# A change to a kernel

A Trainium2 kernel in raw Bass. Each change is traced through the code before it is run; then its result is given, and at the end why.

## The kernel

This version passes the check below. Parts that the changes do not touch are left out, as marked.

~~~python
import math
from contextlib import ExitStack
import numpy as np
import concourse.bass as bass
from concourse import mybir
F32 = mybir.dt.float32
F32R = mybir.dt.float32r
I32 = mybir.dt.int32
BF16 = mybir.dt.bfloat16
ALU = mybir.AluOpType
ACT = mybir.ActivationFunctionType
P = 128
B, S, D, DC = 16, 256, 256, 512
TILES = B * S // P
TS = S // P
DK = D // P
FK = DC // P
GROUP = 512
GT = GROUP // P
# ... lines 20 to 25 left out
LANES = 4
# ... lines 27 to 52 left out
def need(eng, sem, count):
    if isinstance(count, int) and count <= 0:
        return
    eng.wait_ge(sem, count)
def need_alone(eng, sem, count, passed):
    if isinstance(count, int):
        return need(eng, sem, count)
    eng.wait_ge(sem, count)
    eng.sem_inc(passed, 1)
def over_pairs(eng, n, body):
    body(0, 0)
    body(1, 1)
    with eng.Fori(1, n // 2 - 1) as i:
        body(2 * i, 0)
        body(2 * i + 1, 1)
    body(n - 2, 0)
    body(n - 1, 1)
def beyond(b, n):
    return isinstance(b, int) and b >= n
def is_last(b, n):
    return isinstance(b, int) and b == n - 1
def is_first(b):
    return isinstance(b, int) and b == 0
def build(nc, x, ctx_in, lens, mask, g_xattn, g_ffn, w_in, b_in, g_res, g_init,
          cn_w1, cn_b1, cn_w2, cn_b2, cn_w3, cn_b3, cn_w4, cn_b4,
          gc_w1, gc_b1, gc_w2, gc_b2, gc_w3, gc_b3, adaptive_range,
          w_src, b_src, w_tgt, b_tgt, w_out, b_out, u1, v1, b1, u2, v2, b2, out):
    x_dram = x.rearrange("b (k p) d -> b p k d", p=P)
    ctx_dram = ctx_in.rearrange("b (k p) d -> b p k d", p=P)
    out_dram = out.rearrange("(n c) (k p) d -> n p c k d", c=GROUP // S, p=P)
    with ExitStack() as whole:
        def sb(name, shape, dt=F32, stack=whole):
            return stack.enter_context(nc.sbuf_tensor(name, shape, dt))
        def sem(name):
            return whole.enter_context(nc.semaphore(name))
        bank = [whole.enter_context(nc.psum_tensor(f"bank{i}", [P, 512], F32)) for i in range(8)]
        x_sb = sb("x_sb", [P, TILES, D])
        mu = sb("mu", [P, TILES])
        rstd = sb("rstd", [P, TILES])
        ident = sb("ident", [P, P])
        ones_bf = sb("ones_bf", [P, P], BF16)
        q1_col = sb("q1_col", [P, TS])
        lag_floor = sb("lag_floor", [P, TS])
        neg_half = sb("neg_half", [P, 2 * TS])
        sgn = sb("sgn", [P, 1])
        gates = sb("gates", [P, 4])
        gates_raw = sb("gates_raw", [P, 4])
        mask_b = sb("mask_b", [P, B, S])
        mask_col = sb("mask_col", [P, B, TS])
        gres_col = sb("gres_col", [P, DK])
        bout_b = sb("bout_b", [P, D])
        b2_b = sb("b2_b", [P, D])
        bv_b = sb("bv_b", [P, D])
        arange = sb("arange", [P, 1])
        k_tt = sb("k_tt", [P, 1])
        k_gt = sb("k_gt", [P, 1])
        k_one = sb("k_one", [P, 1])
        wsrcT = sb("wsrcT", [P, FK, 2 * D])
        wtgtT = sb("wtgtT", [P, DK, D])
        woutT = sb("woutT", [P, 2 * DK, D])
        bk_col = sb("bk_col", [P, DK])
        bq_col = sb("bq_col", [P, DK])
        u1_sb = sb("u1_sb", [P, DK, 2 * RANK])
        v1_sb = sb("v1_sb", [P, F // P, P])
# ... lines 117 to 122 stand in the diff
        n_st = sb("n_st", [P, TS, 6])
        n_mv = [sb(f"n_mv{s}", [P, TS, 2]) for s in range(2)]
        n_tmp = [sb(f"n_tmp{s}", [P, TS]) for s in range(2)]
# ... lines 126 to 136 stand in the diff
            a_z = [sb(f"a_z{s}", [P, TS, S], F32, st) for s in range(2)]
            a_e = [sb(f"a_e{s}", [P, TS, S], F32, st) for s in range(2)]
            a_mT = [sb(f"a_mT{s}", [P, TS, S], F32, st) for s in range(2)]
            winT = sb("winT", [P, DK, D], F32, st)
            ginit_b = sb("ginit_b", [P, D], F32, st)
            bin_b = sb("bin_b", [P, D], F32, st)
            patches_b = sb("patches_b", [P, B, S], F32, st)
            ones_row = sb("ones_row", [B, S], F32, st)
            iota_row = sb("iota_row", [P, S], F32, st)
            lens_i = sb("lens_i", [B, S], I32, st)
            lens_f = sb("lens_f", [B, S], F32, st)
            bound = sb("bound", [B, S], F32, st)
            wrap = sb("wrap", [B, S], F32, st)
            boundT = sb("boundT", [P, TS, B], F32, st)
            hit = [[sb(f"hit{s}{j}", [P, S], BF16, st) for j in range(TS)] for s in range(2)]
            bmask = [sb(f"bmask{s}", [P, S], F32, st) for s in range(2)]
            ones_full = sb("ones_full", [P, S], F32, st)
            win_raw = sb("win_raw", [P, DK, D], F32, st)
            wsrc_raw = sb("wsrc_raw", [P, FK, DC], F32, st)
            wtgt_raw = sb("wtgt_raw", [P, DK, D], F32, st)
            wout_raw = sb("wout_raw", [P, DK, 2 * D], F32, st)
        with ExitStack() as st:
            b_o = [sb(f"b_o{g}", [P, DK, GROUP], F32, st) for g in range(LANES)]
            b_h1 = [sb(f"b_h1{g}", [P, DK, GROUP], F32, st) for g in range(LANES)]
            b_h2 = [sb(f"b_h2{s}", [P, GROUP], F32, st) for s in range(2)]
            b_h3 = [sb(f"b_h3{s}", [D // 4, GROUP], F32, st) for s in range(2)]
# ... lines 163 to 169 stand in the diff
            cw4_col = sb("cw4_col", [D // 4, 1], F32, st)
            cw4 = sb("cw4", [D // 4, P], F32, st)
            cb1 = sb("cb1", [P, DK], F32, st)
            cb2 = sb("cb2", [P, 1], F32, st)
            cb3 = sb("cb3", [D // 4, 1], F32, st)
            cb4 = sb("cb4", [P, 1], F32, st)
            gw1 = sb("gw1", [P, DK, D // 2], F32, st)
            gw2 = sb("gw2", [P, D // 4], F32, st)
            gw3_col = sb("gw3_col", [D // 4, 1], F32, st)
            gw3 = sb("gw3", [D // 4, P], F32, st)
# ... lines 180 to 185 stand in the diff
            b_gt = sb("b_gt", [P, 2 * LANES], F32, st)
            b_kb = sb("b_kb", [P, 2 * LANES], F32, st)
        with ExitStack() as st:
            c_s = [sb(f"c_s{h}", [P, TS, QH, S], F32, st) for h in range(2)]
            c_p = [sb(f"c_p{h}", [P, TS, QH, S], F32, st) for h in range(2)]
            c_pT = [sb(f"c_pT{h}", [P, QH, TS * S], F32, st) for h in range(2)]
            c_xnT = [sb(f"c_xnT{s}", [P, DK, S], F32, st) for s in range(2)]
            c_upT = [sb(f"c_upT{s}", [P, DK, S], F32, st) for s in range(2)]
            c_neg = [sb(f"c_neg{s}", [P, S], F32, st) for s in range(2)]
            c_stack = [None, sb("c_stack1", [3 * HD, 2, QH, DK, S], F32R, st)]
            c_stack[0] = sb("c_stack0", [3 * HD, 2, QH, DK, S], F32R, st)
            c_ctx = [sb(f"c_ctx{s}", [P, TS, DC], F32, st) for s in range(2)]
            c_ctxT = [sb(f"c_ctxT{s}", [P, FK, S], F32, st) for s in range(2)]
            c_xn = [sb(f"c_xn{s}", [P, TS, D], F32, st) for s in range(2)]
            c_xnTq = sb("c_xnTq", [P, DK, S], F32, st)
            c_kT = sb("c_kT", [P, DK, S], F32, st)
            c_qT = sb("c_qT", [P, DK, S], F32, st)
            c_parts = sb("c_parts", [P, PARTS, DK, S], F32R, st)
            c_v = [sb(f"c_v{s}", [P, TS, D], F32, st) for s in range(2)]
            c_mx = [sb(f"c_mx{h}", [P, TS, QH], F32, st) for h in range(2)]
            c_nmx = [sb(f"c_nmx{h}", [P, TS, QH], F32, st) for h in range(2)]
            c_sum = [sb(f"c_sum{h}", [P, TS, QH], F32, st) for h in range(2)]
            c_inv = [sb(f"c_inv{h}", [P, TS, QH], F32, st) for h in range(2)]
        with ExitStack() as st:
            sb("c_last", [P, 18 * KB + KB // 2], F32, st)
            d_xn = [sb(f"d_xn{s}", [P, GT, D], F32, st) for s in range(2)]
            d_xnT = [sb(f"d_xnT{s}", [P, DK, GROUP], F32, st) for s in range(2)]
            d_pT = [sb(f"d_pT{s}", [P, GROUP], F32R, st) for s in range(2)]
            v1_hi = sb("v1_hi", [P, F // P, P], F32R, st)
            v1_lo = sb("v1_lo", [P, F // P, P], F32R, st)
            d_h = [sb(f"d_h{s}", [P, 2, GROUP], F32, st) for s in range(2)]
            d_qT = [sb(f"d_qT{s}", [P, GROUP], F32, st) for s in range(2)]
        s_lens, s_wa, s_wb, s_wc, s_wd = (sem(n) for n in ("lens_in", "weights_a_in", "weights_b_in",
                                                           "weights_c_in", "weights_d_in"))
        s_zero, s_const, s_vconst = sem("ident_zeroed"), sem("pool_consts"), sem("dve_consts")
        s_bchain, s_boundT_ps, s_boundT = sem("bound_chain"), sem("boundT_in_psum"), sem("boundT_copied")
        s_hit, s_cnt, s_end, s_patch = (sem("hits_ready"), sem("hit_counts_in_psum"), sem("ends_ready"),
                                        sem("patches_ready"))
        s_winT_ps, s_winT = sem("w_inT_in_psum"), sem("w_inT_ready")
        s_wT_ps, s_wT = sem("weightT_in_psum"), sem("weightT_copied")
        s_gate, s_scaled = sem("gates_ready"), sem("weights_scaled")
        s_passed = sem("waits_passed")
        s_x0_in, s_x_in = sem("first_x_in"), sem("rest_of_x_in")
        a_ctx_in = [sem(f"a_ctx_in{s}") for s in range(2)]
        a_bn, a_stat, a_ssqd, a_pre, a_scale = (sem("a_" + n) for n in (
            "bn_stats", "moments_ready", "square_sums_ready", "scale_chain", "scales_ready"))
        a_xs_ok, a_xsT_ps, a_xsT_ok, a_u_ok = (sem("a_" + n) for n in (
            "xs_ready", "xsT_in_psum", "xsT_copied", "u_ready"))
        a_z_ok, a_e_ok, a_mT_ok, a_out_ps, a_xb, a_x1 = (sem("a_" + n) for n in (
            "lag_ready", "decay_ready", "mix_ready", "out_in_psum", "bias_added", "x_updated"))
        a_nbn, a_nstat, a_npre, a_next = (sem("a_" + n) for n in (
            "next_bn", "next_moments", "next_chain", "next_stats_ready"))
        b_xn_ok, b_xT_ps, b_o_ok = sem("b_xn_ready"), sem("b_xnT_in_psum"), sem("b_state_ready")
        b_ps = [sem(f"b_layer{i}_in_psum") for i in range(1, 5)]
        b_ok = [sem(f"b_layer{i}_ready") for i in range(1, 5)]
        b_gps, b_gok, b_kbok = sem("b_global_in_psum"), sem("b_global_ready"), sem("b_offset_ready")
        b_mid, b_upd = sem("b_update_chain"), sem("b_cycle_done")
        b_back, b_x2 = sem("b_result_in_psum"), sem("b_x_updated")
        b_nbn, b_nstat, b_npre, b_next = (sem("b_" + n) for n in (
            "next_bn", "next_moments", "next_chain", "next_stats_ready"))
        c_ctx_in = [sem(f"c_ctx_in{s}") for s in range(2)]
# ... lines 247 to 260 left out
        s_v1, d_phi = sem("v1_parts_ready"), sem("d_lowrank_high_ready")
        d_xn_ok, d_xT_ps, d_xT_ok, d_p_ps, d_p_ok, d_h_ps, d_h_ok = (sem("d_" + n) for n in (
            "xn_ready", "xnT_in_psum", "xnT_copied", "lowrank_in_psum", "lowrank_copied",
            "hidden_in_psum", "hidden_ready"))
        d_q_ps, d_q_ok, d_y_ps, d_y_ok, d_xb, d_stored = (sem("d_" + n) for n in (
            "second_lowrank_in_psum", "second_lowrank_copied", "out_in_psum", "x_updated",
            "bias_added", "stored"))
        def column(v):
            return v.rearrange("(c p) -> p c", p=P)
        def row_on_all(v):
            return v.partition_broadcast(P)
        loads_a = [
            (win_raw[:], w_in.rearrange("(c p) e -> p c e", p=P)),
            (gres_col[:], column(g_res)), (ginit_b[:], row_on_all(g_init[0:D])),
            (bin_b[:], row_on_all(b_in)), (gates_raw[:, 0:4:2], row_on_all(g_xattn)),
            (gates_raw[:, 1:4:2], row_on_all(g_ffn)), (bout_b[:], row_on_all(b_out)),
            (b2_b[:], row_on_all(b2)), (bv_b[:], row_on_all(b_src[D:2 * D])),
        ]
        loads_c = [
            (wsrc_raw[:], w_src.rearrange("(c p) f -> p c f", p=P)),
            (wtgt_raw[:], w_tgt.rearrange("(c p) f -> p c f", p=P)),
            (wout_raw[:], w_out.rearrange("(c p) f -> p c f", p=P)),
            (bk_col[:], column(b_src[0:D])), (bq_col[:], column(b_tgt)),
            (mask_b[:], mask.partition_broadcast(P)),
            (mask_col[:], mask.rearrange("b (k p) -> p b k", p=P)),
        ]
        loads_b = [
            (cw1[:], cn_w1.rearrange("(c p) e -> p c e", p=P)),
            (cw2[:], cn_w2.rearrange("(c p) e -> p c e", p=P)), (cw3[:], cn_w3),
            (cw4_col[:], cn_w4), (cb1[:], column(cn_b1)), (cb2[:], column(cn_b2)),
            (cb3[:], cn_b3.rearrange("(p c) -> p c", c=1)), (cb4[:], row_on_all(cn_b4)),
            (gw1[:], gc_w1.rearrange("(c p) e -> p c e", p=P)), (gw2[:], gc_w2),
            (gw3_col[:], gc_w3), (gb1[:], column(gc_b1)),
            (gb2[:], gc_b2.rearrange("(p c) -> p c", c=1)), (gb3[:], row_on_all(gc_b3)),
            (arange[:], row_on_all(adaptive_range)),
        ]
        loads_d = [
            (u1_sb[:, :, 0:RANK], u1.rearrange("(c p) r -> p c r", p=P)),
            (u1_sb[:, :, RANK:2 * RANK], u1.rearrange("(c p) r -> p c r", p=P)),
            (v1_sb[0:RANK], v1.rearrange("r (c f) -> r c f", f=P)),
            (v1_sb[RANK:2 * RANK], v1.rearrange("r (c f) -> r c f", f=P)),
            (b1_col[:], column(b1)), (u2_sb[:], u2.rearrange("(c p) r -> p c r", p=P)),
            (v2_sb[0:RANK, :], v2), (v2_sb[RANK:2 * RANK, :], v2),
        ]
        weight_turns = ([(wsrc_raw, o, f, wsrcT) for f in range(FK) for o in range(FK)]
                        + [(wtgt_raw, o, f, wtgtT) for f in range(DK) for o in range(DK)]
                        + [(wout_raw, o, f, woutT) for f in range(2 * DK) for o in range(DK)])
        WT_BANKS = len(weight_turns) // 4
        def scores_free(eng, b, hg):
            n = QH // 2 * (2 * b + hg)
            need(eng, c_pT_act, n)
            need(eng, c_pT_dve, n)
        block = whole.enter_context(nc.Block())
        @block.sync
        def _(sp):
            sp.dma_start(lens_i[:], lens).then_inc(s_lens, 16)
            for dst, src in loads_a:
                sp.dma_start(dst, src, allow_slow_non_contiguous=True).then_inc(s_wa, 16)
            sp.dma_start(a_ctx[0][:], ctx_dram[0]).then_inc(a_ctx_in[0], 16)
            sp.dma_start(a_ctx[1][:], ctx_dram[1]).then_inc(a_ctx_in[1], 16)
            def load_x(q):
                return sp.dma_start(
# ... lines 323 to 346 stand in the diff
            def stream_c(b, s):
                need(sp, c_ctxT_ps, 2 * (b - 1))
                sp.dma_start(c_ctx[s][:], ctx_dram[b]).then_inc(c_ctx_in[s], 16)
            def stack_c(b, s):
                if isinstance(b, int) and b == 1:
                    sp.wait_ge(b_nstat, NG)
                need_alone(sp, c_k_split, 2 * b + 2, s_passed)
                need_alone(sp, c_qlo_ok, b + 1, s_passed)
                need_alone(sp, c_s_ps, 2 * (b - 1), s_passed)
                for c, (first, step) in enumerate(((Q_HI, K_HI - Q_HI), (Q_LO, K_HI - Q_LO), (Q_HI, K_LO - Q_HI))):
                    for j in range(QH):
                        sp.dma_start(
                            c_stack[s][c * HD:(c + 1) * HD, :, j, :, :].rearrange("p a g t -> p a (g t)").bitcast(F32),
                            c_parts[j * HD:(j + 1) * HD, first:first + step + 1:step, :, :]
                            .rearrange("p a g t -> p a (g t)").bitcast(F32)).then_inc(c_stack_in, 16)
            def body_stack(b, s):
                stack_c(b, s)
                if not beyond(b + 2, B):
                    stream_c(b + 2, s)
            stream_c(0, 0)
            stream_c(1, 1)
            over_pairs(sp, B, body_stack)
            def store(n, s):
                need(sp, d_y_ok, 2 * (n + 1))
                sp.dma_start(out_dram[n], x_sb[:, bass.ds(GT * n, GT), :]
                             .rearrange("p (c k) d -> p c k d", k=TS)).then_inc(d_stored, 16)
            over_pairs(sp, NG, store)
            sp.wait_ge(d_stored, 16 * NG)
        @block.gpsimd
        def _(pool):
            nc.gpsimd.memset(ident[:], 0.0).then_inc(s_zero, 1)
            pool.wait_ge(s_zero, 1)
            nc.gpsimd.affine_select(out=ident[:], in_=ident[:], compare_op=ALU.not_equal, fill=1.0,
                                    base=0, pattern=[[-1, P]], channel_multiplier=1).then_inc(s_const, 1)
            nc.gpsimd.iota(iota_row[:], pattern=[[1, S]], base=0, channel_multiplier=0,
                           allow_small_or_imprecise_dtypes=True).then_inc(s_const, 1)
            nc.gpsimd.iota(q1_col[:], pattern=[[P, TS]], base=1, channel_multiplier=1,
                           allow_small_or_imprecise_dtypes=True).then_inc(s_const, 1)
            nc.gpsimd.memset(lag_floor[:], -1.0).then_inc(s_zero, 1)
            pool.wait_ge(s_zero, 2)
            nc.gpsimd.memset(lag_floor[0:1, 0:1], 0.0).then_inc(s_const, 1)
            nc.gpsimd.memset(neg_half[:], -0.5).then_inc(s_const, 1)
            pool.wait_ge(s_const, 5)
            def next_stats(b, s, tiles, mv, tmp, nstat, npre, nnext, count):
                need_alone(pool, nstat, count, s_passed)
                nc.gpsimd.tensor_scalar(tmp[:], mv[:, :, 1], LN_EPS, None, ALU.add).then_inc(npre, 1)
                nc.gpsimd.tensor_copy(mu[:, bass.ds(tiles * b, tiles)], mv[:, :, 0]).then_inc(nnext, 1)
                need(pool, npre, count)
                nc.gpsimd.tensor_tensor(rstd[:, bass.ds(tiles * b, tiles)], tmp[:],
                                        neg_half[:, 0:tiles], ALU.pow).then_inc(nnext, 1)
            def scales_a(b, s):
                need(pool, a_stat, b + 1)
                need(pool, a_xs_ok, b - 1)
                need_alone(pool, a_u_ok, b - 1, s_passed)
                nc.gpsimd.tensor_scalar(a_tmp[s][:, 0:TS], a_mv[s][:, :, 1], 1.0 + RMS_EPS,
                                        RMS_EPS * LN_EPS, ALU.mult, ALU.add).then_inc(a_pre, 1)
                need_alone(pool, a_ssqd, b + 1, s_passed)
                nc.gpsimd.tensor_scalar(a_tmp[s][:, TS:2 * TS], a_ssq[s][:], 1.0 / DC, RMS_EPS,
                                        ALU.mult, ALU.add).then_inc(a_pre, 1)
                need(pool, a_pre, 2 * b + 2)
                nc.gpsimd.tensor_tensor(a_scl[s][:], a_tmp[s][:], neg_half[:], ALU.pow).then_inc(a_scale, 1)
# ... lines 408 to 416 left out
            def body_a(b, s):
# ... lines 418 to 421 left out
                if not is_last(b, B):
# ... lines 423 to 425 left out
            def stats_b(n):
                next_stats(n, n % LANES, GT, b_mv[n % LANES], b_tmp[n % LANES], b_nstat, b_npre, b_next, n + 1)
# ... lines 428 to 441 left out
            def split_q(b):
                need(pool, c_qhi_ok, b + 1)
                nc.gpsimd.tensor_tensor(c_parts[:, Q_LO, :, :], c_qT[:], c_parts[:, Q_HI, :, :].bitcast(F32),
                                        ALU.subtract).then_inc(c_qlo_ok, 1)
            def body_c(b, s):
                if not is_last(b, B):
                    split_k(b + 1)
                    split_q(b + 1)
                    bias_c(b + 1)
                if not is_first(b):
                    next_stats(b - 1, 1 - s, TS, n_mv[1 - s], n_tmp[1 - s], c_nstat, c_npre, c_next, b)
            split_q(0)
            split_k(0)
            bias_c(0)
            stats_b(NG - 2)
            stats_b(NG - 1)
            over_pairs(pool, B, body_c)
            next_stats(B - 1, 1, TS, n_mv[1], n_tmp[1], c_nstat, c_npre, c_next, B)
            def bias_d(n, s):
                need(pool, d_xn_ok, n + 1)
                xb = x_sb[:, bass.ds(GT * n, GT), :]
                nc.gpsimd.tensor_tensor(xb, xb, b2_b[:].unsqueeze(1).to_broadcast([P, GT, D]),
                                        ALU.add).then_inc(d_xb, 1)
            over_pairs(pool, NG, bias_d)
        @block.scalar
        def _(act):
            def ends(b, s):
                need(act, s_cnt, b + 1)
                need(act, s_patch, b - 1)
                nc.scalar.activation(bmask[s][:], bank[2 + s][:, 0:S], ACT.Sign).then_inc(s_end, 1)
            over_pairs(act, B, ends)
            act.wait_ge(s_wa, 16 * len(loads_a))
            nc.scalar.activation(gates[:], gates_raw[:], ACT.Tanh).then_inc(s_gate, 1)
            act.wait_ge(s_winT_ps, 1)
            for c in range(DK):
                op = nc.scalar.activation(winT[:, c, :], bank[6][:, c * D:(c + 1) * D], ACT.Copy,
                                          scale=gres_col[:, c:c + 1])
            op.then_inc(s_winT, 1)
            def weights_turned():
                for t in range(WT_BANKS):
                    raw, _, f, turned = weight_turns[4 * t]
                    act.wait_ge(s_wT_ps, t + 1)
                    rows = 512 // turned.shape[2]
                    nc.scalar.copy(turned[:, f:f + rows, :],
                                   bank[4 + t % 2][:].rearrange("p (f o) -> p f o", f=rows)).then_inc(s_wT, 1)
            def decays_a(b, s):
                need(act, a_ctx_in[s], 8 * (b - s) + 16)
                need(act, a_scale, b - 1)
                for k in range(TS):
                    op = nc.scalar.activation(a_junk[s][k][:], a_ctx[s][:, k, :], ACT.Square,
                                              accum_out=a_ssq[s][:, k:k + 1])
                op.then_inc(a_ssqd, 1)
                need(act, a_z_ok, b + 1)
                need(act, a_mT_ok, b - 1)
                nc.scalar.activation(a_e[s][:], a_z[s][:], ACT.Exp, scale=-DT).then_inc(a_e_ok, 1)
            def turned_a(b, s):
                need(act, a_xsT_ps, b + 1)
                need(act, a_out_ps, b - 1)
                nc.scalar.copy(a_xsT[s][:].rearrange("p c t -> p (c t)"), bank[s][:]).then_inc(a_xsT_ok, 1)
            def body_a(b, s):
                if not beyond(b + 2, B):
# ... lines 503 to 509 stand in the diff
            turned_a(0, 0)
            over_pairs(act, B, body_a)
            act.wait_ge(a_out_ps, B)
            act.wait_ge(s_wb, 16 * len(loads_b))
            def layer_b(layer, slot):
                m = item_at(slot)
                if m is None:
                    return
                g, u = m % LANES, m % 2
                act.wait_ge(b_ps[layer - 1], m + 1)
                if layer == 1:
                    for c in range(DK):
                        op = nc.scalar.activation(b_h1[g][:, c, :], bank[2 * g + c][:], ACT.Gelu,
                                                  bias=cb1[:, c:c + 1])
                elif layer == 2:
                    op = nc.scalar.activation(b_h2[u][:], bank[2 * g][:], ACT.Gelu, bias=cb2[:])
                elif layer == 3:
                    op = nc.scalar.activation(b_h3[u][:], bank[2 * g + 1][0:D // 4, :], ACT.Gelu, bias=cb3[:])
                else:
                    need(act, b_upd, m - 1)
                    op = nc.scalar.activation(b_tt[u][:], bank[2 * g][:], ACT.Tanh, bias=cb4[:], scale=0.5)
                op.then_inc(b_ok[layer - 1], 1)
            def turned_b(n):
                g = n % LANES
                act.wait_ge(b_xT_ps, n + 1)
                for c in range(DK):
                    for q in range(2):
                        op = nc.scalar.activation(
                            b_o[g][:, c, q * S:(q + 1) * S], bank[2 * g + c][:, q * S:(q + 1) * S],
                            ACT.Copy, accum_out=b_sum[:, c, 2 * g + q:2 * g + q + 1])
                op.then_inc(b_o_ok, 1)
            def globals_b(slot):
                work = globals_at(slot)
                if not work:
                    return
                src = bank[2 * (item_at(slot - 1) % LANES) + 1]
                act.wait_ge(b_gps, global_slots_before(slot) + 1)
                for n, layer in work:
                    two = slice(2 * (n % LANES), 2 * (n % LANES) + 2)
                    ps = slice(GCOL * layer, GCOL * layer + 2)
                    if layer == 0:
                        op = nc.scalar.activation(b_g1[:, two], src[:, ps], ACT.Gelu, bias=gb1[:], scale=1.0 / S)
                    elif layer == 1:
                        op = nc.scalar.activation(b_g2[:, two], src[0:D // 4, ps], ACT.Gelu, bias=gb2[:])
                    else:
                        op = nc.scalar.activation(b_gt[:, two], src[:, ps], ACT.Tanh, bias=gb3[:], scale=0.5)
                op.then_inc(b_gok, 1)
            act.wait_ge(s_vconst, 8)
            for n in range(LANES):
                turned_b(n)
            def slot_b(slot):
                layer_b(4, slot - 3)
                layer_b(3, slot - 2)
                for n in range(LANES, NG):
                    if slot == first_slot(n):
                        turned_b(n)
                layer_b(2, slot - 1)
                globals_b(slot)
                layer_b(1, slot)
            for slot in range(SLOTS - 2):
                slot_b(slot)
            act.wait_ge(s_wc, 16 * len(loads_c))
            def ctxT_c(b, s, h, src=4):
                need(act, c_ctxT_ps, 2 * b + 2 - h)
                need(act, c_v_ps, b - 1)
                nc.scalar.copy(c_ctxT[s][:, 2 * h:2 * h + 2, :].rearrange("p c t -> p (c t)"),
                               bank[src + h][:]).then_inc(c_ctxT_ok, 1)
# ... lines 577 to 580 left out
            def xnTq_c(b, src=5):
# ... lines 582 to 584 left out
                nc.scalar.copy(c_xnTq[:].rearrange("p c t -> p (c t)"), bank[src][:]).then_inc(c_xnTq_ok, 1)
# ... lines 586 to 614 left out
            def body_c(b, s):
                last, first, ahead = is_last(b, B), is_first(b), not beyond(b + 2, B)
# ... lines 617 to 650 left out
            act.wait_ge(s_wd, 16 * len(loads_d))
# ... lines 652 to 659 left out
            def body_d(n, s):
                hidden_d(n, 0)
                hidden_d(n, 1)
                if not is_last(n, NG):
                    xnT_d(n + 1, 1 - s)
                hidden_d(n, 2)
                hidden_d(n, 3)
            over_pairs(act, NG, body_d)
        @block.tensor
        def _(pe):
            mm = nc.tensor.matmul
            pe.wait_ge(s_const, 5)
            pe.wait_ge(s_bchain, 4)
            for k in range(TS):
                op = nc.tensor.transpose(bank[0][:, k * B:(k + 1) * B], bound[:, k * P:(k + 1) * P],
                                         ident[0:B, 0:B])
            op.then_inc(s_boundT_ps, 1)
            def count(b, s):
                need(pe, s_hit, b + 1)
                need(pe, s_end, b - 1)
                for k in range(TS):
                    op = mm(bank[2 + s][:, 0:S], ones_bf[:], hit[s][k][:], start=k == 0, stop=k == TS - 1)
                op.then_inc(s_cnt, 1)
            over_pairs(pe, B, count)
            pe.wait_ge(s_wa, 16 * len(loads_a))
            for c in range(DK):
                for o in range(DK):
                    op = nc.tensor.transpose(bank[6][:, c * D + o * P:c * D + (o + 1) * P],
                                             win_raw[:, o, c * P:(c + 1) * P], ident[:])
            op.then_inc(s_winT_ps, 1)
            def turn_weights():
                pe.wait_ge(s_wc, 16 * len(loads_c))
                for t in range(WT_BANKS):
                    need(pe, s_wT, t - 1)
                    for q in range(4):
                        raw, o, f, _ = weight_turns[4 * t + q]
                        op = nc.tensor.transpose(bank[4 + t % 2][:, q * P:(q + 1) * P],
                                                 raw[:, o, f * P:(f + 1) * P], ident[:])
                    op.then_inc(s_wT_ps, 1)
            pe.wait_ge(s_boundT, 1)
            pe.wait_ge(s_winT, 1)
            def turn_a(b, s):
                need(pe, a_xs_ok, b + 1)
                need(pe, a_xsT_ok, b - 1)
                for c in range(DK):
                    for k in range(TS):
                        op = nc.tensor.transpose(bank[s][:, c * S + k * P:c * S + (k + 1) * P],
                                                 a_xs[s][:, k, c * P:(c + 1) * P], ident[:])
                op.then_inc(a_xsT_ps, 1)
            def mix_a(b, s):
                need(pe, a_xsT_ok, b + 1)
                need(pe, a_u_ok, b + 1)
                need(pe, a_mT_ok, b + 1)
                need(pe, a_x1, b - 1)
                for k in range(TS):
                    dst = bank[2 + s][:, k * D:(k + 1) * D]
                    for c in range(DK):
                        mm(dst, a_xsT[s][:, c, k * P:(k + 1) * P], winT[:, c, :], start=c == 0, stop=False)
                    for q in range(TS):
                        op = mm(dst, a_mT[s][:, q, k * P:(k + 1) * P], a_u[s][:, q, :],
                                start=False, stop=q == TS - 1)
                op.then_inc(a_out_ps, 1)
            def body_a(b, s):
# ... lines 723 to 729 stand in the diff
            pe.wait_ge(s_wb, 16 * len(loads_b))
            pe.wait_ge(s_vconst, 8)
            pe.wait_ge(s_wT, WT_BANKS)
            pe.wait_ge(a_xsT_ok, B)
            def layer_b(layer, slot):
                m = item_at(slot)
                if m is None:
                    return
                g, u = m % LANES, m % 2
                lo, hi = bank[2 * g], bank[2 * g + 1]
                if layer == 1:
                    if m % ROUND < LANES:
                        pe.wait_ge(b_o_ok, group_of(m) + 1)
                    else:
                        pe.wait_ge(b_upd, m - LANES + 1)
                    for h in range(DK):
                        for c in range(DK):
                            op = mm((lo, hi)[h][:], cw1[:, c, h * P:(h + 1) * P], b_o[g][:, c, :],
                                    start=c == 0, stop=c == DK - 1)
                elif layer == 2:
                    pe.wait_ge(b_ok[0], m + 1)
                    for c in range(DK):
                        op = mm(lo[:], cw2[:, c, :], b_h1[g][:, c, :], start=c == 0, stop=c == DK - 1)
                elif layer == 3:
                    pe.wait_ge(b_ok[1], m + 1)
                    need(pe, b_gok, global_slots_before(slot + 2))
                    op = mm(hi[0:D // 4, :], cw3[:], b_h2[u][:], start=True, stop=True)
                else:
                    pe.wait_ge(b_ok[2], m + 1)
                    op = mm(lo[:], cw4[:], b_h3[u][:], start=True, stop=True)
                op.then_inc(b_ps[layer - 1], 1)
            def globals_b(slot):
                work = globals_at(slot)
                if not work:
                    return
                dst = bank[2 * (item_at(slot - 1) % LANES) + 1]
                need(pe, b_gok, global_slots_before(slot))
                for n, layer in work:
                    two = slice(2 * (n % LANES), 2 * (n % LANES) + 2)
                    ps = slice(GCOL * layer, GCOL * layer + 2)
                    if layer == 0:
                        for c in range(DK):
                            op = mm(dst[:, ps], gw1[:, c, :], b_sum[:, c, two], start=c == 0, stop=c == DK - 1)
                    elif layer == 1:
                        op = mm(dst[0:D // 4, ps], gw2[:], b_g1[:, two], start=True, stop=True)
                    else:
                        op = mm(dst[:, ps], gw3[:], b_g2[:, two], start=True, stop=True)
                op.then_inc(b_gps, 1)
            def turn_b(n):
                g = n % LANES
                pe.wait_ge(b_xn_ok, n + 1)
                need(pe, b_x2, n - LANES + 1)
                for c in range(DK):
                    for k in range(GT):
                        op = nc.tensor.transpose(bank[2 * g + c][:, k * P:(k + 1) * P],
                                                 b_xn[g][:, k, c * P:(c + 1) * P], ident[:])
                op.then_inc(b_xT_ps, 1)
            def back_b(n):
                g = n % LANES
                pe.wait_ge(b_upd, n // LANES * ROUND + ROUND - LANES + g + 1)
                for k in range(GT):
# ... lines 791 to 813 left out
            def ctxT_c(b, s, h, dst=4):
                need(pe, c_ctx_in[s], 8 * (b - s) + 16)
                need(pe, (c_vraw, c_q_ok)[h], b)
                for c in range(2):
                    for k in range(TS):
                        f = 2 * h + c
                        op = nc.tensor.transpose(bank[dst + h][:, c * S + k * P:c * S + (k + 1) * P],
                                                 c_ctx[s][:, k, f * P:(f + 1) * P], ident[:])
                op.then_inc(c_ctxT_ps, 1)
            def k_c(b, s, dst=4):
                need(pe, c_ctxT_ok, 2 * b + 2)
                for m in range(DK):
                    for f in range(FK):
                        op = mm(bank[dst][:, m * S:(m + 1) * S], wsrcT[:, f, m * P:(m + 1) * P],
                                c_ctxT[s][:, f, :], start=f == 0, stop=f == FK - 1)
                op.then_inc(c_k_ps, 1)
            def xnT_c(b, s, dst=5):
                need(pe, c_xn_ok, b + 1)
                need(pe, c_ctxT_ok, 2 * b + 1)
                for c in range(DK):
                    for k in range(TS):
                        op = nc.tensor.transpose(bank[dst][:, c * S + k * P:c * S + (k + 1) * P],
                                                 c_xn[s][:, k, c * P:(c + 1) * P], ident[:])
                op.then_inc(c_xnT_ps, 1)
            def v_c(b, s, first_part, last_part, dst=4):
                if first_part == 0:
                    need(pe, c_k_ok, b + 1)
                for part in range(first_part, last_part):
                    k, f = divmod(part, FK)
                    op = mm(bank[dst][:, k * D:(k + 1) * D], c_ctxT[s][:, f, k * P:(k + 1) * P],
# ... lines 844 to 846 left out
            def q_c(b, s, dst=5):
                need(pe, c_xnTq_ok, b + 1)
                for m in range(DK):
                    for c in range(DK):
                        op = mm(bank[dst][:, m * S:(m + 1) * S], wtgtT[:, c, m * P:(m + 1) * P],
# ... lines 852 to 862 left out
            def probsT_c(b, hg):
                need(pe, c_pn_ok, 2 * b + hg + 1)
                n = 2 * b + hg + 2
                need(pe, c_s_ok, TS * (min(n, 2 * B) if isinstance(n, int) else n))
# ... lines 867 to 884 left out
            def out_part(s, k, f):
                src = c_xnT[s][:, f, :] if f < DK else c_upT[s][:, f - DK, :]
                return mm(bank[7][:, k * D:(k + 1) * D], src[:, k * P:(k + 1) * P], woutT[:, f, :],
# ... lines 888 to 899 left out
            def xnT_d(n, s):
                need(pe, d_xn_ok, n + 1)
                need(pe, d_p_ok, n)
                for c in range(DK):
                    for k in range(GT):
# ... lines 905 to 907 left out
            def lowrank_d(n, s):
                if is_first(n):
                    pe.wait_ge(s_wd, 16 * len(loads_d))
# ... lines 911 to 914 left out
            def body_c(b, s):
                last, first, ahead = is_last(b, B), is_first(b), not beyond(b + 2, B)
# ... lines 917 to 994 left out
            def body_d(n, s):
                first, last = is_first(n), is_last(n, NG)
# ... lines 997 to 1017 left out
        def _(dve):
# ... lines 1019 to 1071 left out
            def moments_a(b, s):
                for k in range(TS):
                    op = v.bn_stats(a_st[s][:, k, :], x_sb[:, bass.ds(TS * b + k, 1), :].rearrange("p o d -> p (o d)"))
# ... lines 1075 to 1082 left out
                for k in range(TS):
                    op = v.bn_aggr(a_mv[s][:, k, :], a_st[s][:, k, :])
                op.then_inc(a_stat, 1)
            def normalise_a(b, s):
# ... lines 1087 to 1089 left out
                for k in range(TS):
                    op = v.tensor_scalar(a_xs[s][:, k, :], x_sb[:, bass.ds(TS * b + k, 1), :].rearrange("p o d -> p (o d)"),
                                         a_mv[s][:, k, 0:1], a_scl[s][:, k:k + 1], ALU.subtract, ALU.mult)
                op.then_inc(a_xs_ok, 1)
            def operands_a(b, s):
                need(dve, a_ctx_in[s], 8 * (b - s) + 16)
                need(dve, a_out_ps, b - 1)
                for k in range(TS):
                    op = v.scalar_tensor_tensor(a_u[s][:, k, :], a_ctx[s][:, k, 0:D],
                                                a_scl[s][:, TS + k:TS + k + 1], ginit_b[:], ALU.mult, ALU.mult)
# ... lines 1100 to 1111 left out
            def body_a(b, s):
                if not is_last(b, B):
# ... lines 1114 to 1118 left out
                if not is_last(b, B):
                    operands_a(b + 1, 1 - s)
                if isinstance(b, int) and b == 1:
                    dve.wait_ge(s_x_in, 16 * 3)
            def rows(t, count):
                return x_sb[:, bass.ds(t, count), :].rearrange("p k d -> p (k d)")
            def xn_b(n):
                need(dve, b_xT_ps, n - LANES + 1)
                for k in range(GT):
                    t = GT * n + k
                    op = v.tensor_scalar(b_xn[n % LANES][:, k, :], rows(t, 1), mu[:, t:t + 1], rstd[:, t:t + 1],
# ... lines 1130 to 1137 left out
            dve.wait_ge(s_wT, WT_BANKS)
            dve.wait_ge(a_next, 2 * LANES * GT // TS)
            xn_b(0)
            xn_b(1)
            dve.wait_ge(s_wb, 16 * len(loads_b))
# ... lines 1143 to 1176 left out
            def x_b(n):
                dve.wait_ge(b_back, n + 1)
                for h in range(2):
                    xh = rows(GT * n + 2 * h, 2)
# ... lines 1181 to 1183 left out
            def stats_b(n):
# ... lines 1185 to 1187 left out
                for k in range(GT):
                    op = v.bn_stats(b_st[g][:, k, :], rows(GT * n + k, 1))
# ... lines 1190 to 1192 left out
                for k in range(GT):
# ... lines 1194 to 1222 left out
            def biased(dst, src_bank, col, b, ps, ok, used, use_count):
                need(dve, ps, b + 1)
                need(dve, used, use_count)
                for m in range(DK):
                    op = v.scalar_tensor_tensor(dst[:, m, :], src_bank[:, m * S:(m + 1) * S], col[:, m:m + 1],
# ... lines 1228 to 1230 left out
            def v_c(b, s, src=4):
                need(dve, c_v_ps, b + 1)
                need(dve, c_up_ps, 2 * (b - 1))
                v.tensor_tensor(c_v[s][:], bank[src][:].rearrange("p (k d) -> p k d", k=TS),
# ... lines 1235 to 1276 left out
            def xn_d(n, s):
                need(dve, d_xT_ps, n - 1)
                for k in range(GT):
                    t = bass.ds(GT * n + k, 1)
# ... lines 1281 to 1291 left out
            def begin_d():
# ... lines 1293 to 1295 left out
                dve.wait_ge(s_wd, 16 * len(loads_d))
# ... lines 1297 to 1300 left out
            def body_c(b, s):
                last, first = is_last(b, B), is_first(b)
# ... lines 1303 to 1338 left out
            def out_d(n, half):
                need(dve, d_y_ps, 2 * n + half + 1)
                need(dve, d_xb, n + 1)
                xh = x_sb[:, bass.ds(GT * n + 2 * half, 2), :].rearrange("p k d -> p (k d)")
                v.scalar_tensor_tensor(xh, bank[7][:], gates[:, 3:4], xh, ALU.mult, ALU.add).then_inc(d_y_ok, 1)
            def body_d(n, s):
                first, last = is_first(n), is_last(n, NG)
# ... lines 1346 to 1378 left out
~~~

## The check

Each version is built for the chip and then run in the instruction-level simulator with its race detector on. The run must end, and the outputs must be finite and agree with the reference within bounds. A version can fail by a data race, a semaphore race, a deadlock, NaN or inf, wrong values, a read of memory that it has not written, or a refusal by the build. The simulator fills memory that was never written with NaN and refuses most reads of bytes that still belong to an earlier tile.

## Change 1, to the kernel above

~~~diff
--- before.py
+++ after.py
@@ -117,6 +117,11 @@
         b1_col = sb("b1_col", [P, F // P])
         u2_sb = sb("u2_sb", [P, F // P, RANK])
         v2_sb = sb("v2_sb", [P, D])
+        a_ssq = [sb(f"a_ssq{s}", [P, TS]) for s in range(2)]
+        a_st = [sb(f"a_st{s}", [P, TS, 6]) for s in range(2)]
+        a_mv = [sb(f"a_mv{s}", [P, TS, 2]) for s in range(2)]
+        a_tmp = [sb(f"a_tmp{s}", [P, 2 * TS]) for s in range(2)]
+        a_scl = [sb(f"a_scl{s}", [P, 2 * TS]) for s in range(2)]
         b_st = [sb(f"b_st{g}", [P, GT, 6]) for g in range(LANES)]
         b_mv = [sb(f"b_mv{g}", [P, GT, 2]) for g in range(LANES)]
         b_tmp = [sb(f"b_tmp{g}", [P, GT]) for g in range(LANES)]
@@ -126,11 +131,6 @@
         with ExitStack() as st:
             a_ctx = [sb(f"a_ctx{s}", [P, TS, DC], F32, st) for s in range(2)]
             a_junk = [[sb(f"a_junk{s}{k}", [P, DC], F32, st) for k in range(TS)] for s in range(2)]
-            a_ssq = [sb(f"a_ssq{s}", [P, TS], F32, st) for s in range(2)]
-            a_st = [sb(f"a_st{s}", [P, TS, 6], F32, st) for s in range(2)]
-            a_mv = [sb(f"a_mv{s}", [P, TS, 2], F32, st) for s in range(2)]
-            a_tmp = [sb(f"a_tmp{s}", [P, 2 * TS], F32, st) for s in range(2)]
-            a_scl = [sb(f"a_scl{s}", [P, 2 * TS], F32, st) for s in range(2)]
             a_xs = [sb(f"a_xs{s}", [P, TS, D], F32, st) for s in range(2)]
             a_xsT = [sb(f"a_xsT{s}", [P, DK, S], F32, st) for s in range(2)]
             a_u = [sb(f"a_u{s}", [P, TS, D], F32, st) for s in range(2)]
@@ -163,7 +163,7 @@
             b_tt = [sb(f"b_tt{s}", [P, GROUP], F32, st) for s in range(2)]
             b_t0 = [sb(f"b_t0{s}", [P, GROUP], F32, st) for s in range(2)]
             b_t1 = [sb(f"b_t1{s}", [P, GROUP], F32, st) for s in range(2)]
-            b_xn = [sb(f"b_xn{g}", [P, GT, D], F32, st) for g in range(LANES)]
+            b_xn = [sb(f"b_xn{g}", [P, GT, D], F32, st) for g in range(2)]
             cw1 = sb("cw1", [P, DK, D], F32, st)
             cw2 = sb("cw2", [P, DK, D // 2], F32, st)
             cw3 = sb("cw3", [P, D // 4], F32, st)
@@ -180,6 +180,7 @@
             gb1 = sb("gb1", [P, 1], F32, st)
             gb2 = sb("gb2", [D // 4, 1], F32, st)
             gb3 = sb("gb3", [P, 1], F32, st)
+            b_xn += [sb(f"b_xn{g}", [P, GT, D], F32, st) for g in range(2, LANES)]
             b_sum = sb("b_sum", [P, DK, 2 * LANES], F32, st)
             b_g1 = sb("b_g1", [P, 2 * LANES], F32, st)
             b_g2 = sb("b_g2", [D // 4, 2 * LANES], F32, st)
@@ -323,24 +324,24 @@
                     x_sb[:, q * TILES // 4:(q + 1) * TILES // 4, :].rearrange("p (b k) d -> p b k d", k=TS),
                     x_dram[q * B // 4:(q + 1) * B // 4].rearrange("b p k d -> p b k d"))
             load_x(0).then_inc(s_x0_in, 16)
+            for q in range(1, 4):
+                load_x(q).then_inc(s_x_in, 16)
             for dst, src in loads_c:
                 sp.dma_start(dst, src, allow_slow_non_contiguous=True).then_inc(s_wc, 16)
-            for q in range(1, 4):
-                load_x(q).then_inc(s_x_in, 16)
+            for dst, src in loads_d:
+                sp.dma_start(dst, src, allow_slow_non_contiguous=True).then_inc(s_wd, 16)
             def stream_a(b, s):
                 need(sp, a_u_ok, b - 1)
                 need(sp, a_ssqd, b - 1)
                 sp.dma_start(a_ctx[s][:], ctx_dram[b]).then_inc(a_ctx_in[s], 16)
-            stream_a(2, 0)
-            stream_a(3, 1)
-            for dst, src in loads_d:
-                sp.dma_start(dst, src, allow_slow_non_contiguous=True).then_inc(s_wd, 16)
-            sp.wait_ge(s_wT, WT_BANKS)
             sp.wait_ge(s_winT_ps, 1)
             sp.wait_ge(s_patch, B)
-            for dst, src in loads_b:
-                sp.dma_start(dst, src, allow_slow_non_contiguous=True).then_inc(s_wb, 16)
-            with sp.Fori(2, B // 2) as i:
+            for i in range(3):
+                stream_a(2 * i + 2, 0)
+                stream_a(2 * i + 3, 1)
+                for dst, src in loads_b[i::3]:
+                    sp.dma_start(dst, src, allow_slow_non_contiguous=True).then_inc(s_wb, 16)
+            with sp.Fori(4, B // 2) as i:
                 stream_a(2 * i, 0)
                 stream_a(2 * i + 1, 1)
             sp.wait_ge(b_o_ok, 1)
@@ -503,7 +504,7 @@
                     decays_a(b + 2, s)
                 if not is_last(b, B):
                     turned_a(b + 1, 1 - s)
-                if isinstance(b, int) and b == 1:
+                if is_last(b, B):
                     weights_turned()
             decays_a(0, 0)
             decays_a(1, 1)
@@ -723,7 +724,7 @@
                 if not is_last(b, B):
                     turn_a(b + 1, 1 - s)
                 mix_a(b, s)
-                if isinstance(b, int) and b == 1:
+                if is_last(b, B):
                     turn_weights()
             turn_a(0, 0)
             over_pairs(pe, B, body_a)
~~~

### Trace

1. Hunks in order.
 - Hunk 1: `a_ssq`, `a_st`, `a_mv`, `a_tmp`, `a_scl` become whole-kernel tiles.
 - Hunk 2: the same five leave the phase A stack, so later A tiles move down.
 - Hunk 3: `b_xn` starts with two tiles, so `cw1` and the other phase B weights move down 8 KiB.
 - Hunk 4: `b_xn` tiles 2 and 3 come after `gb3`.
 - Hunk 5: on the sync queue, x quarters 1 to 3 go before `loads_c`; `loads_d` is earlier; `stream_a(2..7)` follows the waits on `s_winT_ps` and `s_patch`; the `s_wT` wait is removed; `loads_b` is split in three; the loop starts at 4.
 - Hunks 6 and 7: `weights_turned` and `turn_weights` move from b == 1 to the last b (banks 4 and 5, `s_wT`, `s_wT_ps`).

2. Space. The five tiles hold 8+48+16+16+16 = 104 B per slot, 208 B for two. Phase C is the largest visible stack. With HD 32, QH 4 and PARTS 4 (the values the slices suggest), it is 16+16+16+4+4+2+32+8+8+4+2+2+2+8+4 = 128 KiB plus 256 B. The whole-kernel tiles are about 75 KiB: x 32, mask 16, the three biases 3, wsrcT/wtgtT/woutT 14, the phase D weights about 8, small tiles about 2. The sum is near 203.5 KiB against about 208 KiB usable, as the Trainium skill's SBUF page counts it. In bytes: C 131328, whole about 77000, total about 208300 of about 212,800. RANK and F are not printed, so this is an estimate. The growth of a few hundred bytes leaves about 4 KiB; it fits.

3. Phase A map after the change, in KiB from the stack base: a_ctx 0–8, a_junk 8–16, a_xs 16–20, a_xsT 20–24, a_u 24–28, a_z 28–32, a_e 32–36, a_mT 36–40, winT 40–42, ginit_b 43, bin_b 44, patches_b 44–60, ones_row 60–61, iota_row 61–62, lens_i 62–63, lens_f 63–64, bound 64–65, wrap 65–66, boundT to 66.125, hit to 68.125, bmask to 70.125, ones_full to 71.125, win_raw to 73.125, wsrc_raw to 81.125, wtgt_raw to 83.125, wout_raw to 87.125.

4. Phase B map: b_o 0–16, b_h1 16–32, b_h2 32–36, b_h3 36–40, b_tt/b_t0/b_t1 40–52, b_xn[0..1] 52–60, then cw1 60–62, cw2 62–63, cw3 to 63.25, cw4 0.5, gw1 1, gw2 0.25, gw3 0.5 and some columns: the weights end near 65.6. b_xn[2..3] end near 73.6 and b_sum and the rest near 73.8.

5. Question: do `loads_b` DMAs, now issued while phase A runs, hit live phase A data? They cover 60–65.6: ones_row, iota_row, lens_i, lens_f, bound and the start of wrap. `patches_b`, live for all of phase A, ends at exactly 60, where cw1 starts. Had the five small tiles stayed in the A stack, patches_b would have ended at least 208 B higher, inside cw1. Hunk 2 closes that.

6. Are the tiles at 60–66 dead by then? Sync runs `sp.wait_ge(s_patch, B)` first. Chain: bound is transposed by PE (`s_boundT_ps`), copied (`s_boundT`), hits made (`s_hit`), counted, signed (`s_end`), patches made (`s_patch`). The name and shape of iota_row, compared with boundT, fit hit-making. The lag lines are left out; a lag needs patches_b and q1_col, and no printed line reads iota_row in phase A. Everything visible precedes s_patch = 16.

7. With the `s_wT` wait gone, is any raw weight under `loads_b`? win_raw starts at 71.1 and wsrc_raw at 73.1, both above 65.6. `loads_b` therefore no longer needs the turned weights, and the removed wait guarded nothing that it now covers.

8. Are raw weights overwritten before the late turn? b_xn[3] and b_sum reach wsrc_raw (73.1 up). DVE runs `dve.wait_ge(s_wT, WT_BANKS)` before `xn_b(0)`. ScalarE writes b_sum in `turned_b`, after its own `weights_turned` waited on every `s_wT_ps`. Ordered.

9. b_xn[0..1] over patches_b: the same DVE wait needs the last `weights_turned`, which ScalarE reaches only after `need(act, a_z_ok, b + 1)` for b = 15. All lags are therefore made. b_xn[2] over hit and bmask: the reading matmuls precede `turn_weights` on PE, in order. Closed.

10. Sync queue deadlock? `stream_a(2, 0)` now waits for s_patch = 16. Printed PE and ScalarE code runs `over_pairs(pe, B, count)` and `over_pairs(act, B, ends)` before phase A, with nothing from a_ctx. DVE's patch lines are left out, but before the change sync already required s_patch = 16 with only ctx 0..3 streamed, and the first two ctx loads still go out early. winT needs only loads_a. No cycle is visible.

11. Trips: i = 0, 1, 2 stream b = 2,3 / 4,5 / 6,7; `Fori(4, 8)` streams 8..15. None is missed or repeated. `stream_a(6, 0)` waits a_u_ok 5 and a_ssqd 5, so batch 4, the last user of slot 0, is read. `a_ctx_in` targets stay 8(b−s)+16: 32 for b = 2, 128 for b = 14. `loads_b[i::3]` takes 5+5+5 = 15, and consumers wait for the full 16·15.

12. Moved turns: `body(n - 1, 1)` passes the int 15, so `is_last` holds on both engines, once. PE does mix_a(15), then transposes t = 0, 1, and waits s_wT t−1; ScalarE finishes body 15 and copies bank 4+t%2 after s_wT_ps t+1. Neither waits on the other's later work. PE uses the turned weights only later: it has `pe.wait_ge(s_wT, WT_BANKS)` before phase B touches banks 4 and 5 (lane 2). Phase A uses banks 0–3, and bank 6 for winT. Whether left-out Pool or DVE body lines wait on s_wT inside phase A cannot be seen; DVE's visible wait stands after body_a.

13. x quarters: `s_x_in` has three DMAs and DVE waits 16·3 after b = 1. Only issue order changes. `loads_d` targets are whole-kernel tiles with no earlier use, counted in full on s_wd.

14. Phase C overlay: the B stack has the same total, and C tiles below 58 KiB see the same B tiles (b_xn[0..1] stay at 52–60). c_stack1 at 58–74 covers the reordered part in both versions, and it waits `sp.wait_ge(b_nstat, NG)`, after phase B's updates. c_stack0 at 74–90 lies over the old raw weights, whose transposes fed wsrcT and c_k before `c_k_split`. c_ctx starts at 90, above A's 87.1.

15. Weighing: no fault was found. The riskiest new access is the `loads_b` DMA into 60–65.6 KiB during phase A; it starts exactly where patches_b ends, and `sp.wait_ge(s_patch, B)` closes the rest. The residual risk is a left-out reader of iota_row, or a left-out mid-phase wait on s_wT, which would give a race or a deadlock. The forecast is a pass.

Verdict before the run: it passes the check (chance of passing: 83 in 100).

### Result

The version passed the check.

## Why change 1 passed

A near version read memory that it had not written, or went out of bounds:

~~~text
RuntimeError: Attempt to read data for sbuf tensor patches_b (id: 85) accessed memory that's potentially conflicting with
  - cw1 (line 85, 
~~~

From that version to this one:

~~~diff
--- before.py
+++ after.py
@@ -118,4 +118,9 @@
         u2_sb = sb("u2_sb", [P, F // P, RANK])
         v2_sb = sb("v2_sb", [P, D])
+        a_ssq = [sb(f"a_ssq{s}", [P, TS]) for s in range(2)]
+        a_st = [sb(f"a_st{s}", [P, TS, 6]) for s in range(2)]
+        a_mv = [sb(f"a_mv{s}", [P, TS, 2]) for s in range(2)]
+        a_tmp = [sb(f"a_tmp{s}", [P, 2 * TS]) for s in range(2)]
+        a_scl = [sb(f"a_scl{s}", [P, 2 * TS]) for s in range(2)]
         b_st = [sb(f"b_st{g}", [P, GT, 6]) for g in range(LANES)]
         b_mv = [sb(f"b_mv{g}", [P, GT, 2]) for g in range(LANES)]
@@ -127,9 +132,4 @@
             a_ctx = [sb(f"a_ctx{s}", [P, TS, DC], F32, st) for s in range(2)]
             a_junk = [[sb(f"a_junk{s}{k}", [P, DC], F32, st) for k in range(TS)] for s in range(2)]
-            a_ssq = [sb(f"a_ssq{s}", [P, TS], F32, st) for s in range(2)]
-            a_st = [sb(f"a_st{s}", [P, TS, 6], F32, st) for s in range(2)]
-            a_mv = [sb(f"a_mv{s}", [P, TS, 2], F32, st) for s in range(2)]
-            a_tmp = [sb(f"a_tmp{s}", [P, 2 * TS], F32, st) for s in range(2)]
-            a_scl = [sb(f"a_scl{s}", [P, 2 * TS], F32, st) for s in range(2)]
             a_xs = [sb(f"a_xs{s}", [P, TS, D], F32, st) for s in range(2)]
             a_xsT = [sb(f"a_xsT{s}", [P, DK, S], F32, st) for s in range(2)]
~~~

The riskiest place is the load of the phase B weights while phase A still runs. Sync issues `loads_b[i::3]` in three parts between `stream_a` calls, and `cw1` is the first weight tile.

The near version differs only in where `a_ssq`, `a_st`, `a_mv`, `a_tmp` and `a_scl` are allocated. Inside the phase A stack they take at least 2 × (8 + 48 + 16 + 16 + 16) = 208 bytes ahead of `patches_b`. Without padding, `patches_b` then ends 208 bytes above 60 KiB, while `cw1` starts at 60 KiB: 52 KiB of tiles from `b_o` to `b_t1`, then two `b_xn` tiles of 4 KiB.

The message names that pair: a read of `patches_b` met `cw1`. With the five tiles in the whole-kernel list, `a_ctx` to `bin_b` fill 44 KiB, `patches_b` fills 44 to 60, and `cw1` begins where it ends.

Above 60 KiB the loads cover `ones_row` to part of `wrap`; `sp.wait_ge(s_patch, B)` orders them after the patches are made. That wait cannot protect `patches_b`, whose reads stand in left-out lines: the message shows one that met `cw1`.

The rule comes from the code and the message: stacks closed one after another reuse the same bytes.

The trace in hindsight. The forecast was right. Step 5 decided it: `patches_b` ends at 60 KiB where `cw1` starts, and 208 bytes more in the A stack would have put it inside `cw1`. The near version's message names exactly that pair. Step 2 rested on unprinted RANK and F and on assumed QH and PARTS, step 14 on assumed QH, steps 6 and 9 on left-out lines that make the patches and lags, and step 12 on left-out body lines. The matmuls that step 9 names read only `hit`; no printed line reads `bmask`, so that half of the sentence rests on left-out lines too. The pass shows that the space fits and that, in the simulator, no left-out reader of `iota_row` collides and no left-out wait on `s_wT` deadlocks. Safety on a chip is not run.

To carry over. When loads of a later phase are moved into an earlier phase whose stack shares the same bytes, add up both stacks in bytes, small tiles included, and check that each still-live tile ends before the first loaded tile starts or starts after the last loaded tile ends.
